# A change to a kernel

A Trainium2 kernel in raw Bass for eight cores. Each change is traced through the code before it is run; then its result is given, and at the end why.

## The inputs

From the reference program:

~~~python
kernel_name = 'mk_macaron_d1_jaxref_r8_2299a0'
~~~

The reference program's inputs, by name, type and shape, before any split over the cores:

~~~text
L0_attn_x: float32 [4, 1024, 128]
L0_attn_Wq: float32 [128, 128]
L0_attn_bq: float32 [128]
L0_attn_Wk: float32 [128, 128]
L0_attn_bk: float32 [128]
L0_attn_Wv: float32 [128, 128]
L0_attn_bv: float32 [128]
L0_attn_Wo: float32 [128, 128]
L0_attn_bo: float32 [128]
L0_ffn_Wg: float32 [128, 8]
L0_ffn_bg: float32 [8]
L0_ffn_W1: float32 [8, 128, 512]
L0_ffn_b1: float32 [8, 512]
L0_ffn_W2: float32 [8, 512, 128]
L0_ffn_b2: float32 [8, 128]
~~~

## The kernel

This version passes the check below. Parts that the changes do not touch are left out, as marked.

~~~python
from contextlib import ExitStack
import numpy as np
import concourse.bass as bass
import concourse.mybir as mybir
F32 = mybir.dt.float32
F32R = mybir.dt.float32r
U32 = mybir.dt.uint32
ALU = mybir.AluOpType
ACT = mybir.ActivationFunctionType
AX = mybir.AxisListType
P = 128
D = 128
B, S = 4, 1024
CORES = 8
CORES_PER_SEQ = CORES // B
OWN = S // CORES_PER_SEQ
TILES = S // P
EPS = 1e-5
E = 8
F = 512
HC = F // P
CH = 512
CT = CH // P
W_RING = 4
H_RING = 2
C_RING = 4
SPLIT_AHEAD = 3
GATE_AT = 1
BIASES = E * HC + E
OWN_FIRST = HC + 1
BUSY_FFN = 4, 12
BUSY_LOGITS, BUSY_HIDDEN = 3, 2
BUSY = {("max", 0, OWN_FIRST): 5, ("turn_xn", 1): 7, ("project", 1): 3, ("turn_max",): 6}
BUSY |= {("max", 0, n): 2 for n in range(13, 16)} | {("max", 1, n): 1 if n % 4 else 3 for n in range(16)}
BUSY_DEN = 13
UNIT = 2
LAG = 2
H, DH = 16, 8
HG = 4
G = H // HG
SLOT = P // HG
ROWS = SLOT // DH
PARTS = ROWS - 1
SUM_ROW = 1
KT = S // P
QT = OWN // P
HALF = 512
PAIR = 2
RING = 7
QUERY, KEY, QUERY_SWAPPED, KEY_SWAPPED, VALUE = range(5)
MATS = 5
ATT_LOADS = 5 + G
SCALE = 1.0 / float(np.sqrt(DH))
C_ID, C_IOTA = 0, P
C_MB2 = P + CT * E
C_SLOT = C_MB2 + 1
C_END = C_SLOT + HG
def wait(eng, sem, n):
    if n > 0:
        eng.wait_ge(sem, n)
def three_pass(pe, out, lhs, rhs, start, stop, passes=range(3)):
    pairs = ((0, 0), (1, 0), (0, 1))
    for n in passes:
        a, b = pairs[n]
        ins = pe.matmul(out, lhs[a], rhs[b], start=start and n == 0, stop=stop and n == len(pairs) - 1)
    return ins
class Scope:
    def __init__(self, nc, ctx, tag):
        self.nc, self.ctx, self.tag = nc, ctx, tag
    def sb(self, name, shape, dt=F32):
        return self.ctx.enter_context(self.nc.sbuf_tensor(f"{self.tag}_{name}", shape, dt))
    def psum(self, name, shape):
        return self.ctx.enter_context(self.nc.psum_tensor(f"{self.tag}_{name}", shape, F32))
    def sem(self, name):
        return self.ctx.enter_context(self.nc.semaphore(f"{self.tag}_{name}"))
class Kept:
    def __init__(self, nc, ctx):
# ... lines 78 to 80 left out
        self.ident = self.cst[:, C_ID:C_ID + P]
# ... lines 82 to 90 left out
        self.xn_t = self.turned[:, 0:2, :]
# ... lines 92 to 103 left out
        self.xn = k.sb("xn", [P, QT, D])
# ... lines 105 to 113 left out
        self.att_w_split = k.sem("att_w_split")
# ... lines 115 to 117 left out
        self.xn_ready = k.sem("xn_ready")
        self.xhi_ready = k.sem("xhi_ready")
# ... lines 120 to 125 left out
        self.own_placed = [k.sem(f"own_placed{j}") for j in range(HG)]
def part(h):
    return slice(h * OWN, (h + 1) * OWN)
def att_statistics(dve, kept, h):
    base = 2 * QT * h
    for t in range(QT):
        at = slice(h * OWN + t * P, h * OWN + (t + 1) * P)
        dve.bn_stats(kept.att_stats[:, t, :], kept.x_all[:, at]).then_inc(kept.ln_step, 1)
    dve.wait_ge(kept.ln_step, base + QT)
    for t in range(QT):
        dve.bn_aggr(kept.att_mean_var[:, t, :], kept.att_stats[:, t, :]).then_inc(kept.ln_step, 1)
    dve.wait_ge(kept.ln_step, base + 2 * QT)
    dve.tensor_scalar(kept.att_var_eps[:, :], kept.att_mean_var[:, :, 1], EPS, None, ALU.add).then_inc(kept.var_ready, 1)
def att_root(pool, kept, h):
    pool.wait_ge(kept.var_ready, h + 1)
    pool.tensor_tensor(kept.att_rstd[:, :], kept.att_var_eps[:, :], kept.half_power[:, :], ALU.pow).then_inc(kept.rstd_ready, 1)
def att_normalise(dve, kept, h):
    dve.wait_ge(kept.rstd_ready, h + 1)
    for t in range(QT):
        at = slice(h * OWN + t * P, h * OWN + (t + 1) * P)
        dve.tensor_scalar(kept.xn[:, t, :], kept.x_all[:, at], kept.att_mean_var[:, t, 0:1],
                          kept.att_rstd[:, t:t + 1], ALU.subtract, ALU.mult).then_inc(kept.xn_ready, 1)
def project(pe, kept, out, m, h):
    if h == 1:
        return pe.matmul(out, kept.att_w_raw[:, m, :], kept.xn_others, start=True, stop=True)
    return three_pass(pe, out, [w[:, m, :] for w in kept.att_w], [kept.xn_t[:, p, part(h)] for p in range(2)], True, True)
def rotate(dve, kept, m, h, made, swapped, filled, read):
    a, b = kept.low[m][:, part(h)].bitcast(F32), kept.raw[m][:, part(h)]
    high = kept.high[m][:, part(h)]
    for table, (out, bank, w) in enumerate(((a, made, m), (b, swapped, m + 2))):
        dve.wait_ge(*filled[table])
        dve.scalar_tensor_tensor(out, bank, kept.b_qk[:, w:w + 1], kept.rope[:, table, part(h)],
                                 ALU.add, ALU.mult).then_inc(read[table][0], 1)
    for sem, n in read:
# ... lines 160 to 163 left out
    dve.wait_ge(kept.sum_ready[m], h + 1)
    dve.tensor_tensor(kept.low[m][:, part(h)], b, high.bitcast(F32), ALU.subtract).then_inc(kept.low_ready[m], 1)
def keep_busy(pe, out, left, right, n):
    for _ in range(n):
        pe.matmul(out, left, right, start=True, stop=True)
def slot_rows(kept, n):
    return kept.cst[:, C_SLOT:C_SLOT + HG].unsqueeze(2).to_broadcast([P, HG, n])
def place_queries(sp, kept, out, g, done):
    rows = slice(g * P // ROWS, (g + 1) * P // ROWS)
    for r, p in enumerate((kept.high, kept.high, kept.low)):
        sp.dma_start(out[r::ROWS, :].bitcast(F32), p[QUERY][rows, :].bitcast(F32)).then_inc(done, 16)
def place_keys(sp, kept, out, g, j, h, done, low_waited=None):
    rows = slice((g * HG + j) * DH, (g * HG + j + 1) * DH)
    for r, p in ((0, kept.high), (2, kept.high), (1, kept.low)):
        if p is kept.low and low_waited is not None:
            sp.wait_ge(*low_waited)
        sp.dma_start(out[j * SLOT + r:(j + 1) * SLOT:ROWS, j, :].bitcast(F32),
                     p[KEY][rows, part(h)].bitcast(F32)).then_inc(done, 16)
def ffn_phase(nc, tag, kept, n_tokens, ffn, first, c_dram, out_dram):
    NCH = n_tokens // CH
    LAST = NCH * E - 1
    x_all, ident, w_hi, w_lo, xn_t = kept.x_all, kept.ident, kept.w_hi, kept.w_lo, kept.xn_t
    iota = kept.cst[:, C_IOTA:C_IOTA + CT * E].rearrange("p (t e) -> p t e", e=E)
    with ExitStack() as ctx:
# ... lines 188 to 194 left out
        y_part = ph.sb("y_part", [P, 2, CH])
        y_sum = ph.sb("y_sum", [P, NCH, CH])
        stats = ph.sb("stats", [P, CT, 6])
        mean_var = ph.sb("mean_var", [P, CT, 2])
        var_eps = ph.sb("var_eps", [P, CT])
        rstd = ph.sb("rstd", [P, CT])
        xn = kept.xn
        xn_whole = ph.sb("xn_whole", [P, CH])
        top = ph.sb("top", [P, CT, 8])
        top_at = ph.sb("top_at", [P, CT, 8], U32)
        top_atf = ph.sb("top_atf", [P, CT, 2])
        shifted = ph.sb("shifted", [P, CT, E + 1])
        e_logit = ph.sb("e_logit", [P, CT, E + 1])
        e_sum = ph.sb("e_sum", [P, CT])
        e_two = ph.sb("e_two", [P, CT])
# ... lines 210 to 218 left out
        y_ps = ph.psum("y_ps", [P, 2, CH])
        t_ps = ph.psum("t_ps", [P, CH])
        g_bank = ph.psum("g_bank", [P, CH])
        def own_bank(n):
            return h_ps[:, n, :] if n < HC else g_bank[:, :]
        g_ps = g_bank[:, 0:CT * E].rearrange("p (t e) -> p t e", e=E)
        loaded = ph.sem("loaded")
        x_first = ph.sem("x_first")
# ... lines 227 to 234 left out
        rstd_ready = ph.sem("rstd_ready")
        xn_ready = ph.sem("xn_ready")
        t_filled = ph.sem("t_filled")
        t_drained = ph.sem("t_drained")
        xhi_ready = ph.sem("xhi_ready")
        xlo_ready = ph.sem("xlo_ready")
        g_filled = ph.sem("g_filled")
        shift_ready = ph.sem("shift_ready")
        logit_read = ph.sem("logit_read")
        swapped_read = ph.sem("swapped_read")
        swapped_filled = ph.sem("swapped_filled")
        exp_ready = ph.sem("exp_ready")
        comb_ready = ph.sem("comb_ready")
        h_filled = ph.sem("h_filled")
# ... lines 249 to 260 left out
        LOADS = 4
        FILLED = 4 * first
        t_uses = [("xn", -1), ("gate", -1)]
        for k in range(NCH):
            more = k + 1 < NCH
            t_uses += [("xn", k)] * more + [("gate", k)] * more + [("y", k)] * more
        t_uses += [("att_xn", NCH), ("att_key", NCH), ("att_query", NCH)] * first + [("y", NCH - 1)]
        def t_use(what, k):
            return t_uses.index((what, k))
        UNITS = HC // UNIT
        def unit(n):
            return slice(n * UNIT, (n + 1) * UNIT)
        def added(i):
            k, e = divmod(i, E)
            return k * (E - 1) + e
        def tokens(k):
            return slice(k * CH, (k + 1) * CH)
        def bodies(body):
            for k in range(NCH):
                body(k, first_chunk=k == 0, last=k == NCH - 1)
        block = ctx.enter_context(nc.Block())
        @block.sync
        def _(sp):
            def store_rows(k):
                sp.wait_ge(t_drained, t_use("gate", k - 1) + 1)
                sp.dma_start(c_dram[k], c_rows[:, :]).then_inc(c_stored, 16)
                sp.wait_ge(c_stored, 16 * (k + 1))
            def widen(i):
                k, e = divmod(i, E)
                if i >= C_RING:
                    sp.wait_ge(y_scaled, i - C_RING + 1)
                sp.dma_start(c_wide[:, i % C_RING, :], c_dram[k][e, :].partition_broadcast(P)).then_inc(c_copied[i % C_RING], 16)
            if first:
# ... lines 294 to 321 left out
                sp.dma_start(kept.att_w_raw, ffn["W"].rearrange("m d n -> d m n")).then_inc(kept.att_loaded, 16)
                for i in range(C_RING, NCH * E):
                    if i % E == 0:
                        store_rows(i // E)
                    widen(i)
                sp.wait_ge(kept.first_filled, 2)
                sp.wait_ge(kept.low_ready[KEY], 1)
                for j in range(HG):
                    if j == -(-OWN_FIRST // QT):
                        sp.wait_ge(kept.low_ready[QUERY], 1)
                        place_queries(sp, kept, kept.first_query, 0, kept.query_placed[0])
                    place_keys(sp, kept, kept.own_keys, 0, j, 0, kept.own_placed[j])
            else:
                store_rows(0)
                for i in range(E):
                    widen(i)
                sp.wait_ge(t_drained, t_use("y", 0) + 1)
                sp.dma_start(out_dram.rearrange("(t p) d -> p t d", p=P),
                             x_all[:, tokens(0)].rearrange("p (t d) -> p t d", d=D)).then_inc(stored, 16)
                sp.wait_ge(stored, 16)
        @block.gpsimd
        def _(pool):
            if first:
                pool.memset(kept.wo[:, :, :], 0.0).then_inc(filled, 1)
                pool.memset(kept.half_power[:, :], -0.5).then_inc(filled, 1)
                pool.memset(kept.e_base[:, :, :], float(np.e)).then_inc(filled, 1)
                pool.memset(kept.ones_row[:, :], 1.0).then_inc(filled, 1)
                pool.memset(kept.first_query[:, :].bitcast(F32), 0.0).then_inc(kept.first_filled, 1)
                pool.wait_ge(filled, FILLED)
            def root(k):
                pool.wait_ge(var_ready, k + 1)
                pool.tensor_tensor(rstd[:, :], var_eps[:, :], kept.half_power[:, :], ALU.pow).then_inc(rstd_ready, 1)
            def exponential(k):
                pool.wait_ge(shift_ready, 2 * (k + 1))
                pool.tensor_tensor(e_logit[:, :, :], kept.e_base[:, :, :], shifted[:, :, :], ALU.pow).then_inc(exp_ready, 1)
            root(0)
            for k in range(1, NCH):
                root(k)
                exponential(k)
            if first:
                att_root(pool, kept, 0)
        @block.vector
        def _(dve):
            steps = [0]
            def step(ins):
                ins.then_inc(dve_step, 1)
                steps[0] += 1
            def settled():
                dve.wait_ge(dve_step, steps[0])
            def layernorm_stats(k):
                for t in range(CT):
                    step(dve.bn_stats(stats[:, t, :], x_all[:, k * CH + t * P:k * CH + (t + 1) * P]))
                settled()
                for t in range(CT):
                    step(dve.bn_aggr(mean_var[:, t, :], stats[:, t, :]))
                settled()
                dve.tensor_scalar(var_eps[:, :], mean_var[:, :, 1], EPS, None, ALU.add).then_inc(var_ready, 1)
            def layernorm_apply(k):
                dve.wait_ge(rstd_ready, k + 1)
                for t in range(CT):
                    dve.tensor_scalar(xn[:, t, :], x_all[:, k * CH + t * P:k * CH + (t + 1) * P], mean_var[:, t, 0:1],
                                      rstd[:, t:t + 1], ALU.subtract, ALU.mult).then_inc(xn_ready, 1)
            def transposed_low(k):
                dve.wait_ge(xhi_ready, k + 1)
                dve.tensor_tensor(xn_t[:, 1, tokens(k)], xn_whole[:, :], xn_t[:, 0, tokens(k)].bitcast(F32),
                                  ALU.subtract).then_inc(xlo_ready, 1)
            def wide(ap, n=E):
                return ap.unsqueeze(2).to_broadcast([P, CT, n])
            def gate_shift(k):
                dve.wait_ge(g_filled, k + 1)
                for t in range(CT):
                    step(dve.max(top[:, t, :], g_ps[:, t, :]))
                settled()
                dve.tensor_tensor(shifted[:, :, 0:E], g_ps[:, :, :], wide(top[:, :, 0]), ALU.subtract).then_inc(shift_ready, 1)
                dve.tensor_tensor(shifted[:, :, E], top[:, :, 1], top[:, :, 0], ALU.subtract).then_inc(shift_ready, 1)
            def gate_places(k):
                for t in range(CT):
                    step(dve.max_index(top_at[:, t, :], top[:, t, :], g_ps[:, t, :]))
                settled()
                dve.tensor_copy(top_atf[:, :, :], top_at[:, :, 0:2]).then_inc(logit_read, 1)
                dve.wait_ge(logit_read, k + 1)
                step(dve.tensor_tensor(hit[:, :, :, :], iota.unsqueeze(2).to_broadcast([P, CT, 2, E]),
                                       top_atf[:, :, :].unsqueeze(3).to_broadcast([P, CT, 2, E]), ALU.is_equal))
            def gate_weights(k):
                dve.wait_ge(exp_ready, k + 1)
                settled()
                step(dve.tensor_reduce(e_sum[:, :], e_logit[:, :, 0:E], AX.X, ALU.add))
                step(dve.tensor_scalar(e_two[:, :], e_logit[:, :, E], 1.0, None, ALU.add))
                step(dve.tensor_tensor(second_part[:, :, :], hit[:, :, 1, :], wide(e_logit[:, :, E]), ALU.mult))
                settled()
                step(dve.scalar_tensor_tensor(denominator[:, :], e_sum[:, :], 1e-8, e_two[:, :], ALU.mult, ALU.add))
                step(dve.tensor_tensor(numerator[:, :, :], hit[:, :, 0, :], second_part[:, :, :], ALU.add))
                settled()
                step(dve.reciprocal(reciprocal[:, :], denominator[:, :]))
                settled()
            def gate_combine(k):
                dve.tensor_tensor(comb[:, :, :], numerator[:, :, :], wide(reciprocal[:, :]), ALU.mult).then_inc(comb_ready, 1)
            def scale_result(i):
                k, e = divmod(i, E)
                dve.wait_ge(c_copied[i % C_RING], 16 * (i // C_RING + 1))
                dve.wait_ge(w2_done, i + 1)
                out = y_sum[:, k, :] if e == 0 else y_part[:, i % 2, :]
                dve.scalar_tensor_tensor(out, y_ps[:, i % 2, :], kept.b_col[:, E * HC + e:E * HC + e + 1],
                                         c_wide[:, i % C_RING, :], ALU.add, ALU.mult).then_inc(y_scaled, 1)
            def sum_result(i):
                k, e = divmod(i, E)
                if e == 0:
                    return
                dve.wait_ge(y_scaled, i + 1)
                wait(dve, y_added, added(i - 1))
                dve.tensor_tensor(y_sum[:, k, :], y_sum[:, k, :], y_part[:, i % 2, :], ALU.add).then_inc(y_added, 1)
            def hidden_low(i, n):
                dve.wait_ge(hi_ready, UNITS * i + (n + 1))
                wait(dve, w2_done, i - 1)
                c = unit(n)
                dve.tensor_tensor(h_lo[:, i % 2, c], h[:, i % H_RING, c], h_hi[:, i % 2, c].bitcast(F32),
                                  ALU.subtract).then_inc(lo_ready, 1)
            def add_result(k):
                n = t_use("y", k)
                dve.wait_ge(t_filled, n + 1)
                dve.tensor_tensor(x_all[:, tokens(k)], x_all[:, tokens(k)], t_ps[:, :], ALU.add).then_inc(t_drained, 1)
            def split(e):
                if e < SPLIT_AHEAD:
                    dve.wait_ge(w_high_act, e + 1)
                else:
                    dve.wait_ge(w_loaded[e % W_RING], 32 * (e // W_RING + 1))
                    dve.tensor_copy(w_hi[:, e, :], w_raw[:, e % W_RING, :]).then_inc(w_high, 1)
                    dve.wait_ge(w_high, e - SPLIT_AHEAD + 1)
                dve.tensor_tensor(w_lo[:, e, :], w_raw[:, e % W_RING, :], w_hi[:, e, :].bitcast(F32),
                                  ALU.subtract).then_inc(w_split, 1)
            if first:
                dve.wait_ge(x_first, 16)
            layernorm_stats(0)
            layernorm_apply(0)
            if first:
                split(0)
            transposed_low(0)
            if first:
                split(1)
            gate_shift(0)
            gate_places(0)
            gate_weights(0)
            gate_combine(0)
            if first:
                split(2)
            def body(k, first_chunk, last):
                for e in range(E):
                    i = k * E + e
                    if i > LAG:
                        scale_result(i - LAG - 1)
                    if not first_chunk and e == LAG:
                        sum_result(i - LAG - 1)
                    if first and last and e == 4:
                        dve.wait_ge(kept.xhi_ready, 1)
                        dve.tensor_tensor(xn_t[:, 1, part(0)], t_ps[:, :], xn_t[:, 0, part(0)].bitcast(F32),
                                          ALU.subtract).then_inc(t_drained, 1)
                    if not last and e == 0:
                        if first:
                            dve.wait_ge(x_rest, 16)
                        layernorm_stats(k + 1)
                    if not last and e == 1:
                        layernorm_apply(k + 1)
                    if not last and e == 2:
                        transposed_low(k + 1)
                    if not last and e == 4:
                        gate_shift(k + 1)
                    for n in range(UNITS):
                        if i > 0:
                            hidden_low(i - 1, n)
                        if n == 0 and i > LAG and not (not first_chunk and e == LAG):
                            sum_result(i - LAG - 1)
                    if not first_chunk and e == 2:
                        add_result(k - 1)
                        if first and last:
                            dve.wait_ge(t_drained, t_use("y", k - 1) + 1)
                            att_statistics(dve, kept, 0)
                    if first and last and e == 3:
                        att_normalise(dve, kept, 0)
                    if first and last and e in (5, 6):
                        m, what = ((KEY, "att_key"), (QUERY, "att_query"))[e - 5]
                        n = t_use(what, NCH) + 1
                        rotate(dve, kept, m, 0, t_ps[:, :], g_bank[:, :], ((t_filled, n), (swapped_filled, e - 4)),
                               ((t_drained, n), (swapped_read, e - 4)))
                    if not last and e == 5:
                        gate_places(k + 1)
                    if not last and e == 6:
                        gate_weights(k + 1)
                        gate_combine(k + 1)
                    if first and first_chunk and e + SPLIT_AHEAD < E:
                        split(e + SPLIT_AHEAD)
                    if first and first_chunk and e + SPLIT_AHEAD == E:
                        dve.tensor_copy(kept.own_keys, slot_rows(kept, OWN)).then_inc(kept.first_filled, 1)
                    if first and not first_chunk and e == 0:
                        dve.wait_ge(kept.att_loaded, 16 * ATT_LOADS)
                        dve.tensor_copy(kept.att_w[0][:, :, :], kept.att_w_raw).then_inc(kept.att_w_split, 1)
                        dve.wait_ge(kept.att_w_split, 1)
                        dve.tensor_tensor(kept.att_w[1][:, :, :], kept.att_w_raw,
                                          kept.att_w[0][:, :, :].bitcast(F32), ALU.subtract).then_inc(kept.att_w_split, 1)
            bodies(body)
            def own_maximum(n):
                j, q = divmod(n, QT)
                dve.wait_ge(own_max_filled, n + 1)
                dve.tensor_reduce(kept.neg_max_part[:, 0, q, j:j + 1], own_bank(n), AX.X, ALU.max,
                                  negate=True).then_inc(own_max_read, 1)
            scale_result(LAST - 2)
            hidden_low(LAST, 0)
            sum_result(LAST - 2)
            hidden_low(LAST, 1)
            scale_result(LAST - 1)
            sum_result(LAST - 1)
            if first:
                for n in range(OWN_FIRST - 1):
                    own_maximum(n)
            scale_result(LAST)
            sum_result(LAST)
            if first:
                own_maximum(OWN_FIRST - 1)
            add_result(NCH - 1)
        @block.scalar
        def _(act):
            def transposed_high(k, n):
                act.wait_ge(t_filled, n + 1)
                wait(act, xlo_ready, k)
                wait(act, g_filled, k)
                act.activation(xn_whole[:, :], t_ps[:, :], ACT.Copy).then_inc(t_drained, 1)
                act.wait_ge(t_drained, n + 1)
                act.activation(xn_t[:, 0, tokens(k)], xn_whole[:, :], ACT.Copy).then_inc(xhi_ready, 1)
            def gate_out(k, n):
                act.wait_ge(t_filled, n + 1)
                wait(act, c_stored, 16 * k)
                act.activation(c_rows[:, :], t_ps[0:E, :], ACT.Copy, scale=0.5).then_inc(t_drained, 1)
            def gelu(k, e, n):
                i = k * E + e
                if i >= H_RING:
                    act.wait_ge(lo_ready, UNITS * (i - H_RING) + n + 1)
                for c in range(n * UNIT, (n + 1) * UNIT):
                    act.wait_ge(h_filled, first + HC * i + (c + 1))
                    act.activation(h[:, i % H_RING, c, :], h_ps[:, c, :], ACT.Gelu_apprx_tanh,
                                   bias=kept.b_col[:, e * HC + c:e * HC + c + 1]).then_inc(gelu_done, 1)
            def hidden_high(i, n):
                act.wait_ge(gelu_done, HC * i + (n + 1) * UNIT)
                wait(act, w2_done, i - 1)
                act.activation(h_hi[:, i % 2, unit(n)], h[:, i % H_RING, unit(n)], ACT.Copy).then_inc(hi_ready, 1)
            def weights_high(e):
                act.wait_ge(w_loaded[e % W_RING], 32)
                act.activation(w_hi[:, e, :], w_raw[:, e, :], ACT.Copy).then_inc(w_high_act, 1)
            if first:
                weights_high(0)
                act.wait_ge(h_filled, 1)
                act.activation(kept.b_col[:, :], h_ps[:, HC - 1, 0:BIASES], ACT.Copy).then_inc(b_ready, 1)
            transposed_high(0, t_use("xn", -1))
            if first:
                weights_high(1)
            act.wait_ge(shift_ready, 2)
            act.activation(e_logit[:, :, :], shifted[:, :, :], ACT.Exp).then_inc(exp_ready, 1)
            if first:
                weights_high(2)
                act.wait_ge(b_ready, 1)
            def body(k, first_chunk, last):
                for e in range(E):
                    i = k * E + e
                    if not last and e == 2:
                        transposed_high(k + 1, t_use("xn", k))
                    if first and last and e == 4:
                        act.wait_ge(t_filled, t_use("att_xn", NCH) + 1)
                        act.activation(xn_t[:, 0, part(0)], t_ps[:, :], ACT.Copy).then_inc(kept.xhi_ready, 1)
                    for n in range(UNITS):
                        gelu(k, e, n)
                        if i > 0:
                            hidden_high(i - 1, n)
                        if first_chunk and (e, n) == (GATE_AT, 0):
                            gate_out(0, t_use("gate", -1))
                        if not last and (e, n) == (E - 1, UNITS - 1):
                            gate_out(k + 1, t_use("gate", k))
            bodies(body)
            for n in range(UNITS):
                hidden_high(LAST, n)
        @block.tensor
        def _(pe):
            def turn(n, ins_of):
                wait(pe, t_drained, n)
                for t in range(CT):
                    ins = ins_of(t)
                ins.then_inc(t_filled, 1)
            def turn_xn(k, n):
                def tile(t):
                    pe.wait_ge(xn_ready, CT * k + t + 1)
                    return pe.transpose(t_ps[:, t * P:(t + 1) * P], xn[:, t, :], ident)
                turn(n, tile)
            def logit_bias(k):
                wait(pe, logit_read, k)
                pe.matmul(g_ps[:, :, :], kept.ones_row[:, :], kept.bg_row[:, :].unsqueeze(1).to_broadcast([1, CT, E]),
                          start=True, stop=False)
            def logits(k, n):
                pe.wait_ge(t_drained, n + 1)
                for t in range(CT):
                    ins = pe.matmul(g_ps[:, t, :], xn_whole[:, t * P:(t + 1) * P], kept.wg[:, :], start=False, stop=t == CT - 1)
                ins.then_inc(g_filled, 1)
            def turn_gate(k, n):
                pe.wait_ge(comb_ready, k + 1)
                turn(n, lambda t: pe.transpose(t_ps[0:E, t * P:(t + 1) * P], comb[:, t, :], ident))
            def turn_result(k):
                pe.wait_ge(y_added, added(k * E + E - 1))
                turn(t_use("y", k), lambda t: pe.transpose(t_ps[:, t * P:(t + 1) * P], y_sum[:, k, t * P:(t + 1) * P], ident))
            def first_product(k, e):
                i = k * E + e
                def block(c, passes):
                    at = slice(c * P, (c + 1) * P)
                    return three_pass(pe, h_ps[:, c, :], [w_hi[:, e, at], w_lo[:, e, at]],
                                      [xn_t[:, p, tokens(k)] for p in range(2)], True, True, passes)
                ahead = range(UNIT if i == 0 else 0)
                for c in ahead:
                    block(c, range(2))
                if i == 0:
                    pe.wait_ge(xlo_ready, 1)
                for c in range(HC):
                    if i > 0:
                        pe.wait_ge(gelu_done, HC * i + (c + 1 - HC))
                    block(c, range(2, 3) if c in ahead else range(3)).then_inc(h_filled, 1)
            def second_product(i):
                e = i % E
                wait(pe, y_scaled, i - 1)
                for c in range(HC):
                    if c % UNIT == 0:
                        pe.wait_ge(lo_ready, UNITS * i + c // UNIT + 1)
                    at = slice(F + c * P, F + (c + 1) * P)
                    ins = three_pass(pe, y_ps[:, i % 2, :], [w_hi[:, e, at], w_lo[:, e, at]],
                                     [h_hi[:, i % 2, c, :], h_lo[:, i % 2, c, :]], c == 0, c == HC - 1)
                ins.then_inc(w2_done, 1)
            if first:
                pe.wait_ge(filled, FILLED)
                keep_busy(pe, h_ps[:, 0, :], kept.wo[:, 0, :], kept.wo[:, :, :].rearrange("p t c -> p (t c)"), BUSY_FFN[0])
                pe.wait_ge(loaded, 16 * LOADS + 16)
                pe.transpose(h_ps[:, HC - 1, 0:BIASES], b_rows[:, :], ident[0:BIASES, 0:BIASES]).then_inc(h_filled, 1)
            logit_bias(0)
            if not first:
                keep_busy(pe, h_ps[:, HC - 1, :], kept.w_hi[:, 0, 0:P], kept.w_hi[:, 0, 0:CH], BUSY_FFN[1])
            turn_xn(0, t_use("xn", -1))
            keep_busy(pe, h_ps[:, 0, :], kept.w_hi[:, 0, 0:P], kept.w_hi[:, 0, 0:CH], 0 if first else BUSY_LOGITS)
            logits(0, t_use("xn", -1))
            keep_busy(pe, h_ps[:, 0, :], kept.w_hi[:, 0, 0:P], kept.w_hi[:, 0, 0:CH], 0 if first else BUSY_HIDDEN)
            if first:
                pe.wait_ge(b_ready, 1)
            pe.wait_ge(xhi_ready, 1)
            def body(k, first_chunk, last):
                for e in range(E):
                    i = k * E + e
                    if first and first_chunk:
                        pe.wait_ge(w_split, e + 1)
                    if not first_chunk and e == 0:
                        pe.wait_ge(xlo_ready, k + 1)
                    first_product(k, e)
                    if first_chunk and e == GATE_AT:
                        turn_gate(0, t_use("gate", -1))
                    if not last and e == E - 1:
                        turn_gate(k + 1, t_use("gate", k))
                    if not first_chunk and e == LAG:
                        turn_result(k - 1)
                    if i >= LAG:
                        second_product(i - LAG)
                    if not last and e == 1:
                        turn_xn(k + 1, t_use("xn", k))
                    if not last and e == 3:
                        logit_bias(k + 1)
                        logits(k + 1, t_use("xn", k))
                    if first and last and e == 3:
                        pe.wait_ge(kept.xn_ready, QT)
                        turn(t_use("att_xn", NCH), lambda t: pe.transpose(t_ps[:, t * P:(t + 1) * P], kept.xn[:, t, :], ident))
                    if first and last and e in (4, 5):
                        m, what = ((KEY, "att_key"), (QUERY, "att_query"))[e - 4]
                        pe.wait_ge(kept.att_w_split, 2)
                        pe.wait_ge(t_drained, t_use(what, NCH))
                        wait(pe, logit_read, NCH)
                        wait(pe, swapped_read, e - 4)
                        project(pe, kept, t_ps[:, :], m, 0).then_inc(t_filled, 1)
                        project(pe, kept, g_bank[:, :], m + 2, 0).then_inc(swapped_filled, 1)
            def own_maximum(n):
                j, q = divmod(n, QT)
                if n == 0:
                    pe.wait_ge(kept.query_placed[0], 16 * PARTS)
                    pe.wait_ge(gelu_done, HC * NCH * E)
                    pe.wait_ge(swapped_read, 2)
                if q == 0:
                    pe.wait_ge(kept.own_placed[j], 16 * PARTS)
                pe.matmul(own_bank(n), kept.first_query[:, q * P:(q + 1) * P], kept.own_keys[:, j, :],
                          start=True, stop=True).then_inc(own_max_filled, 1)
            bodies(body)
            second_product(LAST - 1)
            if first:
                for n in range(OWN_FIRST):
                    own_maximum(n)
            second_product(LAST)
            turn_result(NCH - 1)
def attention_phase(nc, tag, kept):
    x_all, ident = kept.x_all, kept.ident
    with ExitStack() as ctx:
        ph = Scope(nc, ctx, tag)
        BLOCKS = OWN // SLOT
        DEN_STEPS = 4
        query = [kept.first_query, ph.sb("query", [P, OWN], F32R)]
        query_max = ph.sb("query_max", [P, 2, OWN], F32R)
        key_more = ph.sb("key", [P, 4, HG, OWN], F32R)
        keys = [(kept.own_keys, key_more[:, 0]), (key_more[:, 1], key_more[:, 2]), (kept.xn_keys, key_more[:, 3])]
# ... lines 725 to 758 left out
        UNITS = HG * QT * 2
        PAIRS = HG // PAIR
        POS = PAIRS * KT
        EXPS = PAIR * POS
        def unit(u):
            j, rest = divmod(u, 2 * QT)
            return j, rest // 2, rest % 2
        OWN_AFTER = OWN_FIRST + RING - 2
        start = [("max", 0, n) for n in range(OWN_FIRST, OWN_AFTER)] + [("turn_xn", 1)]
        start += [("project", 1), ("swapped", 1), ("value", 0), ("value", 1)] + [("max", 0, n) for n in range(OWN_AFTER, HG * QT)]
        start += [("max", 1, n) for n in range(HG * QT)] + [("turn_max",)]
        start_place = {u: n for n, u in enumerate(start)}
        def bank_of(u):
            return (start_place[u] - len(start)) % RING
        def start_bank(u):
            return ring_ps[:, bank_of(u), :]
        def start_drained(u):
            return pro_drained[bank_of(u)]
        def start_count(u):
            return sum(bank_of(v) == bank_of(u) for v in start[:start_place[u] + 1])
        def placed(t):
            return 16 * PARTS * (1, 2, 4, 6)[t]
        S_RING = RING // 2
        A_RING = RING - S_RING
        SUMS_AT = 1
        DEN_AT = range(2, 2 + DEN_STEPS)
        OUTPUT_AT, LAST_OUTPUT_AT = 9, POS - 1
        TURN_AT = POS - 2
        TURN, OUTPUT = UNITS, UNITS + 1
        a_uses = [[[] for p in range(POS)] for g in range(G)]
        coming = [(t, u) for t in range(1, G) for u in range(UNITS)]
        for g in range(G - 1):
            for p in range(POS):
                at_once = 3 - p % 2 if g == 0 and p < 12 else 2
                if g == G - 2 and not coming:
                    at_once = 0
                a_uses[g][p] = [coming.pop(0) for n in range(at_once)]
            a_uses[g][TURN_AT].append((g + 1, TURN))
            if g > 0:
                a_uses[g][OUTPUT_AT].append((g, OUTPUT))
        assert not coming
        EARLY = 2
        a_order = [use for g in range(G) for p in range(POS) for use in a_uses[g][p]]
        def place(t, u):
            return a_order.index((t, u))
        def a_bank(n):
            return ring_ps[:, n % A_RING, :]
        def s_bank(n):
            return ring_ps[:, A_RING + n % S_RING, :]
        WIDE = RING // PAIR
        def wide_bank(p):
            return ring_ps[:, p % WIDE * PAIR:(p % WIDE + 1) * PAIR, :]
        def out_tile(s, q):
            if s == G - 1:
                return ring_ps[:, q, 0:D]
            bank = a_bank(place(s + 1, OUTPUT)) if s < G - 2 else ring_ps[:, RING - 1, :]
            return bank[:, q * D:(q + 1) * D]
        def wait_output(eng, s):
            if s < G - 2:
                eng.wait_ge(a_filled, place(s + 1, OUTPUT) + 1)
            else:
                eng.wait_ge(out_done, s - (G - 2) + 1)
        block = ctx.enter_context(nc.Block())
        @block.sync
        def _(sp):
            sp.wait_ge(query_filled, 1)
            place_queries(sp, kept, query[1], 1, query_placed[1])
            sp.wait_ge(others_filled, 1)
            sp.wait_ge(kept.high_ready[KEY], 2)
            for j in range(HG):
                place_keys(sp, kept, keys[0][1], 0, j, 1, key_placed[j], (kept.low_ready[KEY], 2))
            sp.wait_ge(key_filled[1], 2)
            both = key_more[:, 1:3]
            for j in range(HG):
                sp.wait_ge(key_placed[j], placed(0))
                rows = slice((HG + j) * DH, (HG + j + 1) * DH)
                for r, p in enumerate((kept.high, kept.low, kept.high)):
                    sp.dma_start(both[j * SLOT + r:(j + 1) * SLOT:ROWS, :, j, :].bitcast(F32),
                                 p[KEY][rows, :].bitcast(F32).rearrange("p (h s) -> p h s", h=2)).then_inc(key_placed[j], 16)
            for g in range(G):
                t = g + 2
# ... lines 840 to 852 left out
        def _(pool):
# ... lines 854 to 861 left out
            def fill(out):
                pool.memset(out.bitcast(F32), 0.0).then_inc(key_zeroed, 1)
            fill(keys[2][1])
            for u in (("project", 1), ("value", 0), ("value", 1)):
                pool.wait_ge(start_drained(u), start_count(u))
            fill(keys[2][0])
# ... lines 868 to 871 left out
            pool.wait_ge(key_filled[2], 2 * HG)
            x = x_all[:, part(0)].rearrange("p (t d) -> p t d", d=D)
            pool.tensor_tensor(x, x, kept.b_o[:, :].unsqueeze(1).to_broadcast([P, QT, D]), ALU.add).then_inc(bo_added, 1)
            for s in range(G - 1):
# ... lines 876 to 878 left out
        def _(dve):
            def start_maximum(h, n):
                u = ("max", h, n)
                j, q = divmod(n, QT)
                dve.wait_ge(pro_filled, start_place[u] + 1)
                dve.tensor_reduce(neg_max_part[:, h, q, j:j + 1], start_bank(u), AX.X, ALU.max,
                                  negate=True).then_inc(start_drained(u), 1)
            def maximum(t, u):
                n = place(t, u)
                if u == 0:
                    dve.wait_ge(max_ready, t)
                dve.wait_ge(a_filled, n + 1)
                j, q, h = unit(u)
                dve.tensor_reduce(neg_max_part[:, h, q, j:j + 1], a_bank(n), AX.X, ALU.max,
                                  negate=True).then_inc(a_drained, 1)
            cols = max_cols[:, :, :].rearrange("p q (j c) -> p q j c", c=SLOT)
            def max_columns(t):
                for out in (neg_max[:, :, :], cols[:, :, :, ROWS - 1].bitcast(F32R)):
                    dve.tensor_tensor(out, neg_max_part[:, 0], neg_max_part[:, 1], ALU.min).then_inc(max_joined, 1)
                dve.wait_ge(max_joined, 2 * (t + 1))
                dve.tensor_tensor(cols[:, :, :, 2 * ROWS - 1], neg_max[:, :, :], cols[:, :, :, ROWS - 1],
                                  ALU.subtract).then_inc(max_ready, 1)
            def queries_with_max(t, bank, drained):
                dve.tensor_tensor(query_max[:, t % 2, :], query[t % 2][:, :].bitcast(F32), bank, ALU.add).then_inc(drained, 1)
            def den(s, n):
# ... lines 904 to 915 left out
                elif n == 3:
                    wait(dve, head_scaled, s)
                    ins = dve.transpose(den_back[:, :], blocks.rearrange("p b c -> p (b c)"))
                ins.then_inc(den_step, 1)
# ... lines 920 to 941 left out
            def add_output(bank, done):
                dve.wait_ge(bo_added, 1)
                dve.tensor_tensor(x_all[:, part(0)], x_all[:, part(0)], bank, ALU.add).then_inc(done, 1)
            for g in range(G):
                for p in range(POS):
# ... lines 947 to 976 left out
        def _(act):
            act.activation(keys[0][1], slot_rows(kept, OWN), ACT.Copy).then_inc(others_filled, 1)
            u = ("turn_xn", 1)
            act.wait_ge(pro_filled, start_place[u] + 1)
            act.activation(kept.xn_others, start_bank(u), ACT.Copy).then_inc(start_drained(u), 1)
            def take_values(h):
                u = ("value", h)
                act.wait_ge(pro_filled, start_place[u] + 1)
                act.wait_ge(value_filled, 2 * (h + 1))
                act.activation(value[:, h * QT:(h + 1) * QT, :, 0::ROWS],
                               start_bank(u).rearrange("p (t h d) -> p t h d", t=QT, h=H), ACT.Copy).then_inc(start_drained(u), 1)
            for h in range(2):
                act.activation(keys[1][h], slot_rows(kept, OWN), ACT.Copy).then_inc(key_filled[1], 1)
            for h in range(2):
                take_values(h)
            def take_sums(s):
                act.wait_ge(o_done, KT * (s + 1))
                if s >= 2:
                    wait_output(act, s - 2)
                act.activation(head_sum[:, s % 2, :], o_ps[:, :], ACT.Copy).then_inc(sum_ready, 1)
            for g in range(G):
                for p in range(POS):
                    k, pair = divmod(p, PAIRS)
                    wait(act, o_done, g * KT + (k - 1))
                    if g < G - 1:
                        for n in range(PAIR):
# ... lines 1003 to 1013 left out
        def _(pe):
            def busy(out, n):
                keep_busy(pe, out, kept.w_hi[:, 0, 0:P], kept.w_hi[:, 0, 0:OWN], n)
            def make(u):
                bank = start_bank(u)
                busy(o_ps[:, :], BUSY.get(u, 0))
                wait(pe, start_drained(u), start_count(u) - 1)
                if u[0] == "value":
                    if u[1] == 1:
# ... lines 1023 to 1031 left out
                elif u[0] == "turn_xn":
                    pe.wait_ge(kept.xn_ready, 2 * QT)
                    for t in range(QT):
                        ins = pe.transpose(bank[:, t * P:(t + 1) * P], kept.xn[:, t, :], ident)
# ... lines 1036 to 1051 left out
            def maximum(t, u):
                n = place(t, u)
                j, q, h = unit(u)
                wait(pe, a_drained, n - A_RING + 1)
                if u == 0:
                    pe.wait_ge(query_placed[t % 2], 16 * PARTS * (t // 2 + 1))
                if (q, h) == (0, 0):
                    pe.wait_ge(key_placed[j], placed(t))
                pe.matmul(a_bank(n), query[t % 2][:, q * P:(q + 1) * P], keys[t % len(keys)][h][:, j, :],
                          start=True, stop=True).then_inc(a_filled, 1)
            def turn_max(t):
                n = place(t, TURN)
                wait(pe, a_drained, n - A_RING + 1)
                pe.wait_ge(max_ready, t + 1)
                for q in range(QT):
                    ins = pe.transpose(a_bank(n)[:, q * P:(q + 1) * P], max_cols[:, q, :], ident)
                ins.then_inc(a_filled, 1)
            def take(g, p, n):
                for t, u in a_uses[g][p][n:n + 1]:
                    if u < UNITS:
                        maximum(t, u)
                    elif u == TURN:
                        turn_max(t)
                    else:
                        output(t - 1)
            def score(g, p, n):
# ... lines 1078 to 1084 left out
                if g < G - 1:
                    wait(pe, exp_done, g * EXPS + i - S_RING + 1)
                    out = s_bank(g * EXPS + i)
                else:
# ... lines 1089 to 1093 left out
            def sums(g, k):
                pe.wait_ge(exp_done, g * EXPS + HG * (k + 1))
                if k == 0:
                    wait(pe, sum_ready, g)
                    if g == 0:
                        for h in range(2):
                            pe.wait_ge(start_drained(("value", h)), start_count(("value", h)))
                for j in range(HG):
                    ins = pe.matmul(o_ps[j * SLOT:(j + 1) * SLOT, :], value[:, k, g * HG + j, :], prob[:, k % 2, j, :],
                                    start=k == 0, stop=k == KT - 1)
                ins.then_inc(o_done, 1)
            def output(s):
                if s < G - 2:
                    pe.wait_ge(a_drained, place(s + 1, OUTPUT) - A_RING + 1)
                for q in range(QT):
                    pe.wait_ge(head_scaled, s + 1 + (q if s == G - 1 else 0))
                    ins = pe.matmul(out_tile(s, q), head_sum[:, s % 2, q * P:(q + 1) * P], kept.wo[:, s, :],
                                    start=True, stop=True)
                    if s == G - 1 or q == QT - 1:
                        ins.then_inc(out_done if s >= G - 2 else a_filled, 1)
# ... lines 1114 to 1138 left out
def program(nc, a, out):
    with ExitStack() as ctx:
        kept = Kept(nc, ctx)
        c_dram = [nc.dram_tensor(f"combine_weights{n}", (E, CH), F32, kind="Internal").ap() for n in range(3)]
        ffn_phase(nc, "ffn1", kept, S, a, True, c_dram[0:2], None)
        attention_phase(nc, "attn", kept)
        ffn_phase(nc, "ffn2", kept, OWN, a, False, c_dram[2:], out)
def constants():
    c = np.zeros((P, C_END), np.float32)
    c[:, C_ID:C_ID + P] = np.eye(P)
    c[:, C_IOTA:C_IOTA + CT * E] = np.tile(np.arange(E), CT)
    c[:, C_MB2] = np.arange(P) // E == 1
    c[:, C_SLOT:C_SLOT + HG] = np.arange(P)[:, None] // SLOT == np.arange(HG)
    return c
def token_order(core):
    return np.roll(np.arange(S), -OWN * (core % CORES_PER_SEQ))
def rotary_table(order):
    freq = 1.0 / 10000.0 ** (np.arange(0, DH, 2) / DH)
    freqs = np.concatenate((freq, freq))[::2]
    angle = order[None, :] * np.repeat(freqs, 2)[:, None]
    sign = np.where(np.arange(DH) % 2, 1, -1)[:, None]
    table = np.stack((np.cos(angle), sign * np.sin(angle)), axis=1)
    return np.tile(table, (H, 1, 1)).reshape(P, 2 * S).astype(np.float32)
def shared_arrays(inputs):
    a = {n: np.ascontiguousarray(inputs["L0_ffn_" + n]) for n in ("Wg", "bg", "W1", "b1", "W2", "b2")}
    swapped = np.arange(D) ^ 1
    q, k, v = (inputs["L0_attn_W" + n] for n in "qkv")
    a["W"] = np.stack((q, k, q[:, swapped], k[:, swapped], v))
    q, k, v = (inputs["L0_attn_b" + n] for n in "qkv")
    a["b_qk"] = np.stack((q, k, q[swapped], k[swapped], v), axis=1)
    a["b_v"] = np.ascontiguousarray(inputs["L0_attn_bv"])
    a["b_o"] = np.ascontiguousarray(inputs["L0_attn_bo"])
    a["Wo"] = np.ascontiguousarray(inputs["L0_attn_Wo"])
    a["constants"] = constants()
    return a
def core_arrays(x, core):
    order = token_order(core)
    return {"x": np.ascontiguousarray(x[core // CORES_PER_SEQ][order]), "rope": rotary_table(order)}
def kernel(**inputs):
# ... lines 1178 to 1183 left out
    args = {n: nc.dram_tensor(f"in_{n}", v.shape, mybir.dt.from_np(v.dtype), kind="ExternalInput").ap()
            for n, v in arrays[0].items()}
    out = nc.dram_tensor("out_0", (OWN, D), F32, kind="ExternalOutput").ap()
# ... lines 1187 to 1190 left out
~~~

## The check

Each version is built for the chip and then run in the instruction-level simulator with its race detector on. The run must end, and the outputs must be finite and agree with the reference within bounds. A version can fail by a data race, a semaphore race, a deadlock, NaN or inf, wrong values, a read of memory that it has not written, or a refusal by the build. The simulator fills memory that was never written with NaN and refuses most reads of bytes that still belong to an earlier tile.

## Change 1, to the kernel above

~~~diff
--- before.py
+++ after.py
@@ -355,6 +355,7 @@
                 pool.wait_ge(shift_ready, 2 * (k + 1))
                 pool.tensor_tensor(e_logit[:, :, :], kept.e_base[:, :, :], shifted[:, :, :], ALU.pow).then_inc(exp_ready, 1)
             root(0)
+            exponential(0)
             for k in range(1, NCH):
                 root(k)
                 exponential(k)
@@ -460,18 +461,16 @@
                 split(1)
             gate_shift(0)
             gate_places(0)
-            gate_weights(0)
-            gate_combine(0)
             if first:
                 split(2)
             def body(k, first_chunk, last):
                 for e in range(E):
                     i = k * E + e
-                    if i > LAG:
+                    if i > LAG + 1:
                         scale_result(i - LAG - 1)
                     if not first_chunk and e == LAG:
                         sum_result(i - LAG - 1)
-                    if first and last and e == 4:
+                    if first and last and e == 5:
                         dve.wait_ge(kept.xhi_ready, 1)
                         dve.tensor_tensor(xn_t[:, 1, part(0)], t_ps[:, :], xn_t[:, 0, part(0)].bitcast(F32),
                                           ALU.subtract).then_inc(t_drained, 1)
@@ -481,15 +480,20 @@
                         layernorm_stats(k + 1)
                     if not last and e == 1:
                         layernorm_apply(k + 1)
-                    if not last and e == 2:
+                    if not last and e == 3:
                         transposed_low(k + 1)
                     if not last and e == 4:
                         gate_shift(k + 1)
                     for n in range(UNITS):
                         if i > 0:
                             hidden_low(i - 1, n)
-                        if n == 0 and i > LAG and not (not first_chunk and e == LAG):
+                        if n == 0 and i > LAG + 1 and not (not first_chunk and e == LAG):
                             sum_result(i - LAG - 1)
+                    if first_chunk and e == GATE_AT:
+                        gate_weights(0)
+                        gate_combine(0)
+                    if i == LAG + 1:
+                        scale_result(0)
                     if not first_chunk and e == 2:
                         add_result(k - 1)
                         if first and last:
@@ -572,24 +576,22 @@
             transposed_high(0, t_use("xn", -1))
             if first:
                 weights_high(1)
-            act.wait_ge(shift_ready, 2)
-            act.activation(e_logit[:, :, :], shifted[:, :, :], ACT.Exp).then_inc(exp_ready, 1)
-            if first:
-                weights_high(2)
                 act.wait_ge(b_ready, 1)
             def body(k, first_chunk, last):
                 for e in range(E):
                     i = k * E + e
-                    if not last and e == 2:
+                    if not last and e == 3:
                         transposed_high(k + 1, t_use("xn", k))
-                    if first and last and e == 4:
-                        act.wait_ge(t_filled, t_use("att_xn", NCH) + 1)
-                        act.activation(xn_t[:, 0, part(0)], t_ps[:, :], ACT.Copy).then_inc(kept.xhi_ready, 1)
                     for n in range(UNITS):
                         gelu(k, e, n)
+                        if first and i == 0 and n == 0:
+                            weights_high(2)
+                        if first and last and (e, n) == (4, UNITS - 1):
+                            act.wait_ge(t_filled, t_use("att_xn", NCH) + 1)
+                            act.activation(xn_t[:, 0, part(0)], t_ps[:, :], ACT.Copy).then_inc(kept.xhi_ready, 1)
                         if i > 0:
                             hidden_high(i - 1, n)
-                        if first_chunk and (e, n) == (GATE_AT, 0):
+                        if first_chunk and (e, n) == (GATE_AT + 1, 0):
                             gate_out(0, t_use("gate", -1))
                         if not last and (e, n) == (E - 1, UNITS - 1):
                             gate_out(k + 1, t_use("gate", k))
@@ -671,30 +673,30 @@
                     if not first_chunk and e == 0:
                         pe.wait_ge(xlo_ready, k + 1)
                     first_product(k, e)
-                    if first_chunk and e == GATE_AT:
+                    if first_chunk and e == GATE_AT + 1:
                         turn_gate(0, t_use("gate", -1))
                     if not last and e == E - 1:
                         turn_gate(k + 1, t_use("gate", k))
                     if not first_chunk and e == LAG:
                         turn_result(k - 1)
+                    if first and last and e == 4:
+                        pe.wait_ge(kept.xn_ready, QT)
+                        turn(t_use("att_xn", NCH), lambda t: pe.transpose(t_ps[:, t * P:(t + 1) * P], kept.xn[:, t, :], ident))
+                    if first and last and e in (5, 6):
+                        m, what = ((KEY, "att_key"), (QUERY, "att_query"))[e - 5]
+                        pe.wait_ge(kept.att_w_split, 2)
+                        pe.wait_ge(t_drained, t_use(what, NCH))
+                        wait(pe, logit_read, NCH)
+                        wait(pe, swapped_read, e - 5)
+                        project(pe, kept, t_ps[:, :], m, 0).then_inc(t_filled, 1)
+                        project(pe, kept, g_bank[:, :], m + 2, 0).then_inc(swapped_filled, 1)
                     if i >= LAG:
                         second_product(i - LAG)
-                    if not last and e == 1:
+                    if not last and e == 2:
                         turn_xn(k + 1, t_use("xn", k))
                     if not last and e == 3:
                         logit_bias(k + 1)
                         logits(k + 1, t_use("xn", k))
-                    if first and last and e == 3:
-                        pe.wait_ge(kept.xn_ready, QT)
-                        turn(t_use("att_xn", NCH), lambda t: pe.transpose(t_ps[:, t * P:(t + 1) * P], kept.xn[:, t, :], ident))
-                    if first and last and e in (4, 5):
-                        m, what = ((KEY, "att_key"), (QUERY, "att_query"))[e - 4]
-                        pe.wait_ge(kept.att_w_split, 2)
-                        pe.wait_ge(t_drained, t_use(what, NCH))
-                        wait(pe, logit_read, NCH)
-                        wait(pe, swapped_read, e - 4)
-                        project(pe, kept, t_ps[:, :], m, 0).then_inc(t_filled, 1)
-                        project(pe, kept, g_bank[:, :], m + 2, 0).then_inc(swapped_filled, 1)
             def own_maximum(n):
                 j, q = divmod(n, QT)
                 if n == 0:
~~~

### Trace

1. Hunks in order.
 - Pool: `exponential(0)` added after `root(0)`; reads `shifted`, writes `e_logit`, increments `exp_ready`.
 - DVE: `gate_weights(0)`/`gate_combine(0)` move from before the body to e=1, after `hidden_low`; `scale_result(0)` moves within i=3, after `hidden_low`; the attention low part moves from e=4 to e=5; `transposed_low(k+1)` moves from e=2 to e=3.
 - ACT: the `Exp` and its `shift_ready` wait go; `weights_high(2)` goes behind `gelu(0,0,0)`; `transposed_high(k+1)` moves to e=3; the attention high copy goes behind `gelu(1,4,1)`; `gate_out(0)` moves to e=2.
 - PE: `turn_gate(0)` moves to e=2, `turn_xn(k+1)` to e=2, the attention turn to e=4, the projections to e=5 and 6, all three attention pieces now before `second_product`.

2. Pool exponential. Does `kept.e_base` hold values? In ffn1 `pool.wait_ge(filled, FILLED)` waits for 4, and the fills include `e_base`; the tensor persists to ffn2. The operand shapes are those of `exponential(1)`, all in SBUF. It waits for `shift_ready` 2, which is both DVE writes of `shifted`. `gate_weights(0)` waits for `exp_ready` 1, now from Pool alone. `root(1)` sits behind `exponential(0)`, which needs only `gate_shift(0)`, and DVE does that before its body.

3. Could `gate_shift(1)` overwrite `shifted`, or `exponential(1)` overwrite `e_logit`, too soon? `gate_shift(1)` is at e=4, after `gate_weights(0)` at e=1 has waited for `exp_ready` 1. The reads of `e_logit` are counted in `dve_step`, and a `settled()` follows before shift_ready 3 and 4. Both closed.

4. Removed ACT wait. `shift_ready >= 2` also implied `g_filled` 1. The next ACT overwrite of `xn_whole` carries `wait(act, xlo_ready, k)` and `wait(act, g_filled, k)` with k=1, so both readers of chunk 0 on other engines, DVE and PE, are covered explicitly. `act.wait_ge(b_ready, 1)` remains for ffn1; ffn2 uses the finished `b_col`.

5. Does `weights_high(2)` behind a gelu make a cycle? DVE `split(2)` waits for `w_high_act` 3 before its body. ACT needs `h_filled` 2 and 3, so PE needs `w_split` 1, `xlo_ready` 1 and `b_ready` 1. `split(0)` and `transposed_low(0)` precede `split(2)` on DVE. PE's e=1 needs `w_split` 2, also earlier. PE's e=2 needs 3, which follows. There is no cycle.

6. The gate at e=1 and 2. DVE e=0 has `layernorm_stats(1)` and `split(3)`; e=1 has `layernorm_apply(1)`, `hidden_low(0,0..1)`, then the gate weights. `hidden_low(0,1)` needs ACT `hidden_high(0,1)` at i=1, after `gelu(0,1,1)`; PE has `first_product(0,1)` for it. comb_ready becomes 1. PE e=2: `first_product(0,2)`, then `turn_gate` with t_drained 1, t_filled 2. ACT e=2, n=0: `gelu(0,2,0)` needs `lo_ready` 1, then `hidden_high(1,0)`, then `gate_out`; t_drained 2. PE goes on with `second_product(0)` (lo_ready 2, set at DVE e=1), then `turn_xn(1, 2)` with t_drained 2 and xn_ready 8; t_filled 3.

7. Does moving the gate behind DVE e=0 wait for a load that SP issues only after `store_rows(0)`? DVE e=0 needs `x_rest` and the fourth weight load. The SP lines that issue these are left out, so this is unseen and no fault can be laid on it. The load for `split(4)` is harmless either way: that split is after the gate weights, and `gate_out` needs only splits 0 to 2.

8. e=3. ACT `transposed_high(1)` waits for t_filled 3, xlo_ready 1, g_filled 1; t_drained 3, xhi_ready 2. DVE `transposed_low(1)` at e=3 follows. PE e=3 runs `first_product(0,3)` (gelu_done up to 12, from chunk i=2), `second_product(1)` (lo_ready 4, from DVE e=2), `logit_bias(1)`, and `logits(1)` with t_drained 3. DVE e=4 meets g_filled 2. The counts match `t_uses`: xn 0, gate 1, xn 2, gate 3, y 4.

9. `scale_result(0)`. At i=3 the top condition `i > LAG + 1` is false, and `if i == LAG + 1` supplies it once. The skipped `sum_result(0)` returns at e=0 anyway. Does the delay block `hidden_low(2)`? It needs `w2_done` 1, from PE e=2. `second_product(2)` at i=4 needs `y_scaled` 1, given at DVE i=3. `scale_result(1)` is at i=4 as before. The order y_scaled 1, 2, ... is kept.

10. Attention in chunk 1 (i=8..15). DVE e=2 `add_result(0)` gives t_drained 5; e=3 normalises. PE e=4: `first_product(1,4)`, kept.xn_ready 4, turn with t_drained 5; t_filled 6. ACT has done `gelu(1,4,1)`, so PE's blocks are not held up; it copies `t_ps`. DVE e=5 first does `scale_result(10)`, needing w2_done 11 from PE i=12 after the turn: its lo_ready 22 comes from DVE i=11 and y_scaled 9 from the same trip. Then `kept.xhi_ready` 1 and the low part; t_drained 6. ACT and DVE reads of the `t_ps` bank are ordered by xhi_ready.

11. Projections. PE e=5: t_drained 6, logit_read 2, `swapped_read` 0; t_filled 7, swapped_filled 1. DVE e=5 `rotate` wants `(t_filled, 7)` and `(swapped_filled, 1)`: equal. Before it, `hidden_low(12)` needs ACT i=13, and PE has issued `first_product(1,5)`. PE e=6: t_drained 7, swapped_read 1; t_filled 8, swapped_filled 2, which `rotate` at DVE e=6 wants. DVE's top of e=6 needs w2_done 12 from `second_product(11)` at PE e=5, after the key projection and with lo_ready 24 from DVE e=4. PE's `second_product(12)` at e=6 needs lo_ready 26, from DVE e=5 before its rotate. No cycle. `att_query` has count 7 and the last y 8, unchanged.

12. ffn2, NCH=1: chunk 0 is first and last, `first` is False. The gate runs at e=1, the turn and `gate_out` at e=2, `scale_result(0)` at i=3. SP stores after t_drained 2 and widens four copies before it waits for y_scaled. The moved `not last` pieces do not run. `gate_weights` here settles `hit` first.

13. PSUM. The Trainium skill forbids two engines on one bank at once. `t_ps` turns still wait on `t_drained`; `g_bank` is rewritten only after logit_read 2, which follows every gate read on DVE.

14. Forecast: no printed line fails. The riskiest move is the gate behind DVE e=0 and the attention turn ahead of `second_product`; the latter closes on kept.xn_ready from DVE e=3. The left-out load order of step 7 is the remaining doubt. A pass is expected.

Verdict before the run: it passes the check (chance of passing: 83 in 100).

### Result

The version passed the check.

## Why change 1 passed

A near version deadlocked:

~~~text
DeadlockException: Deadlock detected!
simulate(): machine quiescent with 12 timeline(s) still parked — deadlock:
  Core 0: ACT waits for PE, PE waits for ACT.
  Core 0: ACT is stuck at I-559 (EventSemaphore, just before kernel.py:550): ffn1_t_filled (Sem136) is 1 and must be >= 3. PE I-862 (Matmult, kernel.py:611) would add 1, but comes 4 instructions after I-855, where PE is stuck; 7 more instructions would add to it.
  Core 0: PE is stuck at I-855 (EventSemaphore, just before kernel.py:611): ffn1_t_drained (Sem137) is 1 and must be >= 2. ACT I-560 (Activation, kernel.py:550) would add 1, but comes 1 instruction after I-559, where ACT is stuck; 7 more instructions would add to it.
[cut]
~~~

From that version to this one:

~~~diff
--- before.py
+++ after.py
@@ -481,5 +481,5 @@
                     if not last and e == 1:
                         layernorm_apply(k + 1)
-                    if not last and e == 2:
+                    if not last and e == 3:
                         transposed_low(k + 1)
                     if not last and e == 4:
@@ -581,5 +581,5 @@
                 for e in range(E):
                     i = k * E + e
-                    if not last and e == 2:
+                    if not last and e == 3:
                         transposed_high(k + 1, t_use("xn", k))
                     for n in range(UNITS):
@@ -693,5 +693,5 @@
                     if i >= LAG:
                         second_product(i - LAG)
-                    if not last and e == 1:
+                    if not last and e == 2:
                         turn_xn(k + 1, t_use("xn", k))
                     if not last and e == 3:
~~~

The tightest place is the one `t_ps` bank, whose uses follow `t_uses`: xn 0, gate 1, xn 2. The code's rule is that use n starts on PE only at `t_drained` n, and that `transposed_high(k + 1, ...)` waits for `t_filled` n + 1. Change 1 put use 1 at trip 2: `turn_gate(0, ...)` on PE, and `gate_out(0, ...)` on ACT behind `gelu(0, 2, 0)`. Use 2 must therefore stand later on both queues.

Here PE issues `turn_gate` (`t_filled` 2) and then, in the same trip, `turn_xn(1, 2)`. ACT runs `gate_out` (`t_drained` 2) in trip 2 and `transposed_high(1, 2)` at the top of trip 3.

The near version kept use 2 one trip earlier. PE at e=1 waited for `t_drained` >= 2 while `turn_gate` stood behind it. ACT at the top of e=2 waited for `t_filled` >= 3 while `gate_out` stood behind it. Both counts stayed at 1, as the message says for I-855 and I-559. I-560 is likely the copy in `transposed_high` itself. Moving only the PE line or only the ACT line would still leave a cycle (not run).

On a chip. No chip run of this version is shown, and a pass in the simulator leaves that open.

The trace in hindsight. Steps 6 and 8 decided it: they list the `t_ps` order with its counts (`t_filled` 2, `t_drained` 2, `t_filled` 3) and agree with `t_uses`.

Step 7, "gate_out needs only splits 0 to 2", is false: `split(3)` stands in DVE trip 0, before `gate_weights(0)`, so splits 0 to 3 come first. Step 13, "`g_bank` is rewritten only after logit_read 2", is false: `logit_bias(1)` rewrites it after `logit_read` 1, and the second swapped projection also waits for `swapped_read` 1.

Step 7 rested on left-out SP loads; the pass settles that `x_rest` and the fourth weight load do not hang the gate in the simulator. Step 14 did not name the shared bank's order as the riskiest place.

To carry over. When one use of a bank whose uses are counted in a fixed order moves to a later trip, check on each queue, filler and drainer, that the next use still stands behind it.
